# A change to a kernel

A Trainium2 kernel in raw Bass. Each change is traced through the code before it is run; then its result is given, and at the end why.

## The inputs

From the reference program:

~~~python
kernel_name = 'mk_adaln_d1_jaxref_r8_aaa1b8'
~~~

The reference program's inputs, by name, type and shape:

~~~text
L0_attn_resid_pre: float32 [8, 512, 256]
L0_attn_Wq: float32 [2048, 256]
L0_attn_Wk: float32 [2048, 256]
L0_attn_Wv: float32 [2048, 256]
L0_attn_Wo: float32 [256, 2048]
L0_ffn_w_gate: float32 [256, 1024]
L0_ffn_w_up: float32 [256, 1024]
L0_ffn_w_down: float32 [1024, 256]
L0_c: float32 [8, 256]
L0_wmod: float32 [256, 1536]
~~~

## The kernel

This version passes the check below. Parts that the changes do not touch are left out, as marked.

~~~python
import math
from contextlib import ExitStack
import numpy as np
import concourse.bass as bass
from concourse import mybir
F32 = mybir.dt.float32
F32R = mybir.dt.float32r
BF16 = mybir.dt.bfloat16
F16 = mybir.dt.float16
ACT = mybir.ActivationFunctionType
ALU = mybir.AluOpType
P = 128
B, S, D = 8, 512, 256
H, DH = 16, 128
HD = H * DH
I = 1024
KT = D // P
TT = S // P
GROUP = 4
CT = I // P // GROUP
LN_EPS = 1e-5
CLIP = 1024.0
MASKED = -1e30
SA, CA, GA, SB, CB, GB = range(6)
SLOPE = [float(np.float32((2 ** (-2 ** (-(math.log2(H) - 3)))) ** (h + 1))) for h in range(H)]
AREA = {3: 0, 2: 512, 0: 896, 1: 1024}
BANKS = [[3], [2, 0], [1]]
BANK_COLS = [(0, 512), (512, 1024), (1024, 1280)]
BLOCK_ORDER = [3, 2, 0, 1]
WIDTH = {i: P * (i + 1) for i in range(TT)}
TRI = 1280
BLOCKS_DONE = [1, 3, 4]
PLACES = 13
HALF_AT = {i: 3 * i * P for i in range(TT)}
PROB_SCALE = 2.0 ** 15
def wait_alone(eng, semaphore, value):
    eng.wait_ge(semaphore, value)
    eng.nop(nofuse=True)
def split_passes(hi_l, lo_l, hi_r, lo_r):
    return [(hi_l, hi_r), (hi_l, lo_r), (lo_l, hi_r)]
RING = 6
LAST = B - 1
HEADS = B * H
BEHIND = 2
def slot_uses(g):
# ... lines 46 to 50 left out
    if h == H - 2 and b < LAST:
        uses += [("ln", b + 1, k) for k in range(KT)]
    if ahead:
        uses += [("q", g + 1), ("k", g + 1)]
    if h == H - 2 and b == LAST:
        uses += [("x1", B, k) for k in range(KT)]
    return uses + ([("v", g + 1)] if ahead else [])
USES = [("ln", 0, 0), ("ln", 0, 1), ("q", 0), ("k", 0), ("v", 0)] + sum([slot_uses(g) for g in range(HEADS)], []) \
    + [("z", HEADS - 2), ("h2", 0, 0), ("h2", 0, 1), ("z", HEADS - 1)]
USE = {use: n for n, use in enumerate(USES)}
COPIED = {use: n + 1 for n, use in enumerate([use for use in USES if use[0] in ("z", "q", "k", "v")])}
BASE = 16512
SBUF_END = 229344
KEPT = [("mods", 448), ("hT_hi", 4096), ("hT_lo", 4096), ("xin", 4096), ("h_full", 4096),
        ("wv_hi", 16384), ("wv_lo", 16384)]
ATTENTION = [("wq_hi", 16384), ("wq_lo", 16384), ("wk_hi", 16384), ("wk_lo", 16384), ("wo_hi", 16384), ("wo_lo", 16384),
# ... lines 67 to 69 left out
def offsets(start, sizes):
    at = {}
    for name, size in sizes:
        at[name] = start
        start += size
    return at, start
KEPT_AT, ATTENTION_FROM = offsets(BASE, KEPT)
ATTENTION_AT, SMALL_FROM = offsets(ATTENTION_FROM, ATTENTION)
X1_FIRST_AT = ATTENTION_AT["wq_hi"]
GATE_UP_STAGE_AT = [X1_FIRST_AT + 4096 * (1 + n) for n in range(4)]
MLP_FROM = X1_FIRST_AT + 4096
class Shelf:
    def __init__(self, nc, start):
        self.nc, self.at = nc, start
    def put(self, name, shape, dt):
        size = {F32: 4, F32R: 4, F16: 2, BF16: 2}[dt] * math.prod(shape[1:])
        t = self.nc.alloc_sbuf_tensor_at(name, shape, dt, offset=self.at)
        self.at += -(-size // 32) * 32
        return t
def attention_phase(nc, x, cT, wmod, wqT, wkT, wvT, woT, wg, wu, attn_T, mods, shared):
    with ExitStack() as ctx:
        small = Shelf(nc, SMALL_FROM)
        def at(name, shape, dt):
            return nc.alloc_sbuf_tensor_at(name, shape, dt, offset=ATTENTION_AT[name])
        def over(name, start, shape, dt=F32):
            return nc.alloc_sbuf_tensor_at(name, shape, dt, offset=start)
        def sem(name):
            return ctx.enter_context(nc.semaphore(name))
# ... lines 98 to 115 left out
        x1_first = shared["x1_first"]
        raw = [over("wq_raw", ATTENTION_AT["wq_lo"], [P, KT, HD]), over("wk_raw", ATTENTION_AT["wk_lo"], [P, KT, HD]),
               over("wv_raw", KEPT_AT["wv_lo"], [P, KT, HD]), over("wo_raw", ATTENTION_AT["wo_lo"], [P, H, D])]
        MOD_CHUNKS = 3
        mod_stage = [h_full, over("stage_zT", ATTENTION_AT["zT_hi"], [P, KT, 512]), h_full]
        c_sb = small.put("c_sb", [P, KT, B], F32)
        c_exp = small.put("c_exp", [P, KT, B], F32)
        c_silu = small.put("c_silu", [P, KT, B], F32)
        mod_sign = small.put("mod_sign", [P, 2, B], F32)
        mod_abs = small.put("mod_abs", [P, 2, B], F32)
        mod_ln = small.put("mod_ln", [P, 4], F32)
        gate_now = small.put("gate_now", [P, KT], F32)
        neg_max = small.put("neg_max", [P, TT], F32)
        row_sum = small.put("row_sum", [P, TT], F32)
        row_inv = small.put("row_inv", [P, TT], F32)
        bn = small.put("bn", [P, TT, 6], F32)
        mv = small.put("mv", [P, TT, 2], F32)
        var_eps = small.put("var_eps", [P, TT], F32)
        minus_half = small.put("minus_half", [P, TT], F32)
        rstd = small.put("rstd", [P, TT], F32)
        neg_mean = small.put("neg_mean", [P, TT], F32)
        shift = small.put("shift", [P, TT], F32)
        out_ps = [ctx.enter_context(nc.psum_tensor(f"out_ps{i}", [P, S], F32)) for i in range(KT)]
        ring = [ctx.enter_context(nc.psum_tensor(f"ring{i}", [P, 512], F32)) for i in range(RING)]
        weights_in = [sem(f"weights_in{i}") for i in range(16)]
        mod_staged = [sem(f"mod_staged{i}") for i in range(MOD_CHUNKS)]
        mods_summed = sem("mods_summed")
        c_loaded = sem("c_loaded")
        weights_hi = sem("weights_hi")
        weights_lo = [sem("weights_lo_vector"), sem("weights_lo_gpsimd")]
        mods_copied = sem("mods_copied")
        x_half_loaded = sem("x_half_loaded")
        c_exp_done = sem("c_exp_done")
        c_steps = sem("c_steps")
        c_ready = sem("c_ready")
        mods_steps = sem("mods_steps")
        constants = sem("constants")
        x_loaded = sem("x_loaded")
        stats_steps = sem("stats_steps")
        stats_ready = sem("stats_ready")
        norm_steps = sem("norm_steps")
        x_normed = sem("x_normed")
        mod_picked = sem("mod_picked")
        hT_hi = sem("hT_hi")
        hT_ready = sem("hT_ready")
        ring_filled = sem("ring_filled")
        ring_hi = sem("ring_hi")
        ring_freed = sem("ring_freed")
        max_ready = sem("max_ready")
        exp_done = sem("exp_done")
        inv_ready = sem("inv_ready")
        probs_ready = sem("probs_ready")
        half_hi_ready = sem("half_hi_ready")
        half_lo_ready = sem("half_lo_ready")
        turned_hi_landed = sem("turned_hi_landed")
        turned_lo_landed = sem("turned_lo_landed")
        pT_hi_ready = sem("pT_hi_ready")
        pT_lo_ready = sem("pT_lo_ready")
        out_summed = sem("out_summed")
        gate_picked = sem("gate_picked")
        out_taken = sem("out_taken")
        attn_loaded = sem("attn_loaded")
        gate_up_staged = [sem(f"gate_up_staged{i}") for i in range(4)]
        gate_up_hi = sem("gate_up_hi")
        weights = [(wqT, wq), (wkT, wk), (wvT, wv), (woT, wo)]
        W_ORDER = [(w, c) for c in range(2) for w in range(3)] + [(3, 0)] + [(w, 2) for w in range(3)] + [(3, 1)]
        W_ORDER += [(w, 3) for w in range(3)] + [(3, 2), (3, 3)]
        CHUNK = {use: n for n, use in enumerate(W_ORDER)}
        HI_IN_SLOT = {0: (7, 8, 9), 1: (10, 11, 12), 2: (13,), 3: (14,), 8: (15,)}
        LO_ON = [int(n in (2, 5, 6, 9, 12)) for n in range(len(W_ORDER))]
        LO_IN_SLOT = {g: HI_IN_SLOT[g] for g in range(3)}
        LO_PIECE = {**{3 + a: (14, a) for a in range(4)}, **{9 + a: (15, a) for a in range(4)}}
        GATE_STEPS = [(k, step) for k in (GA, GB) for step in range(4)] + [(CB, 4)]
        def lo_done(n):
            return weights_lo[LO_ON[n]], LO_ON[:n + 1].count(LO_ON[n])
        gate_up_stage = [over(f"gate_up_stage{n}", GATE_UP_STAGE_AT[n], [P, 1024])[:, :] for n in range(4)]
        gate_up_chunks = [(w, k, 1024 * m) for m, w in enumerate((wg, wu)) for k in range(KT)]
        def gate_up_chunk(n, s):
            _, k, start = gate_up_chunks[n]
            return wv[s][:, k, start:start + 1024]
        def chunk_of(t, n):
            w, c = W_ORDER[n]
            return t[w][:, 4 * c:4 * c + 4, :] if w == 3 else t[w][:, :, c * 512:(c + 1) * 512]
        def weight_chunk(n, s):
            return chunk_of([t[s] for _, t in weights], n)
        def weight_source(n):
            w, c = W_ORDER[n]
            src = weights[w][0]
            if w == 3:
                return src[:, c * 1024:(c + 1) * 1024].rearrange("p (a n) -> p a n", a=4)
            return src.rearrange("p (k n) -> p k n", k=KT)[:, :, c * 512:(c + 1) * 512]
        def ring_as(use, like):
            bank = ring[USE[use] % RING]
            return bank[:, :].rearrange("p (t n) -> p t n", t=2) if len(like.shape) == 3 else bank[:, 0:like.shape[1]]
        def slope_scale(g):
            return 1.0 / (math.sqrt(DH) * SLOPE[g % H])
        def v_part(s, n):
            return v[s][:, n // 2 % 2, 2 * (n % 2):2 * (n % 2) + 2, :]
        block = ctx.enter_context(nc.Block())
        @block.sync
        def _(sp):
# ... lines 217 to 219 left out
            sp.dma_start(xin[:, 2:4, :], x0[:, 2:4, :]).then_inc(x_loaded, 16)
            for n in range(len(W_ORDER)):
                for m in {0: (0,), 10: (1,), 11: (2,)}.get(n, ()):
                    if m == 2:
                        sp.wait_ge(hT_ready, KT)
                    sp.dma_start(mod_stage[m][:, :, :], wmod[:, :, m * 512:(m + 1) * 512]).then_inc(mod_staged[m], 16)
                sp.dma_start(chunk_of(raw, n), weight_source(n)).then_inc(weights_in[n], 16)
            def turn(s, landed):
                sp.dma_start_transpose(turned[s][:, :, :], half[s][:, :]).then_inc(landed, 16)
# ... lines 229 to 237 left out
            def store_attention(b, src):
                sp.wait_ge(out_taken, KT * (b + 2))
                sp.dma_start(attn_T[b].rearrange("(k p) n -> p k n", p=P), src[:, :, :]).then_inc(out_T_free, 16)
            def load_x(b):
                sp.wait_ge(hT_ready, KT * b)
                sp.dma_start(xin[:, :, :], x[b % B].rearrange("(t p) d -> p t d", p=P)).then_inc(x_loaded, 16)
            for g in range(HEADS):
# ... lines 245 to 252 left out
                if g == HEADS - 1:
                    sp.wait_ge(ring_filled, USE["k", HEADS - 1] + 1)
                    for n, (w, k, _) in enumerate(gate_up_chunks):
                        sp.dma_start(gate_up_stage[n], w[:, k * 1024:(k + 1) * 1024]).then_inc(gate_up_staged[n], 16)
# ... lines 257 to 259 left out
        def _(pool):
# ... lines 261 to 273 left out
            pool.affine_select(out=diag, in_=diag, compare_op=ALU.is_ge, fill=MASKED, base=0,
                               pattern=[[-1, P]], channel_multiplier=1).then_inc(constants, 1)
            def layernorm_scale(count):
                wait_alone(pool, stats_ready, count)
                pool.tensor_scalar(var_eps[:, :], mv[:, :, 1], LN_EPS, 1.0, ALU.add, ALU.mult).then_inc(norm_steps, 1)
                pool.tensor_scalar(neg_mean[:, :], mv[:, :, 0], -1.0, 1.0, ALU.mult, ALU.mult).then_inc(norm_steps, 1)
                pool.wait_ge(norm_steps, 4 * count - 2)
                pool.tensor_tensor(rstd[:, :], var_eps[:, :], minus_half[:, :], ALU.pow).then_inc(norm_steps, 1)
                pool.wait_ge(norm_steps, 4 * count - 1)
                pool.tensor_tensor(shift[:, :], neg_mean[:, :], rstd[:, :], ALU.mult).then_inc(norm_steps, 1)
                wait_alone(pool, norm_steps, 4 * count)
            def layernorm(tiles, src=xin):
                for t in tiles:
                    pool.tensor_scalar(xin[:, t, :], src[:, t, :], rstd[:, t:t + 1], shift[:, t:t + 1],
                                       ALU.mult, ALU.add).then_inc(x_normed, 1)
            def slot(g):
                b, h = divmod(g, H)
                for n, i in enumerate(BLOCK_ORDER):
                    if n in (0, 3):
                        wait_alone(pool, inv_ready, g * 2 + (1 if n == 0 else 2))
                    blk = probs[:, AREA[i]:AREA[i] + WIDTH[i]]
                    pool.tensor_scalar(blk, blk, row_inv[:, n:n + 1], PROB_SCALE, ALU.mult, ALU.mult).then_inc(probs_ready, 1)
                if g > 0:
                    pool.wait_ge(turned_lo_landed, 16 * g)
                for n, i in enumerate(BLOCK_ORDER):
                    pool.wait_ge(half_hi_ready, g * TT + n + 1)
                    cols = slice(HALF_AT[i], HALF_AT[i] + WIDTH[i])
                    pool.tensor_tensor(half[1][:, cols], probs[:, AREA[i]:AREA[i] + WIDTH[i]], half[0][:, cols],
                                       ALU.subtract).then_inc(half_lo_ready, 1)
                if b < LAST and h == 9:
                    layernorm_scale(b + 2)
                if b < LAST and 10 <= h < 10 + TT:
                    layernorm([h - 10])
                if b < LAST and h == H - 2:
                    h_lo(b + 2, [0])
                for n in LO_IN_SLOT.get(g, ()):
                    weight_lo(n)
            def h_lo(count, ks=range(KT)):
                for k in ks:
                    pool.wait_ge(hT_hi, KT * (count - 1) + k + 1)
                    pool.tensor_tensor(hT[1][:, k, :], h_full[:, k, :], hT[0][:, k, :].bitcast(F32),
                                       ALU.subtract).then_inc(hT_ready, 1)
            def weight_lo(n):
                if LO_ON[n] == 1:
                    pool.wait_ge(weights_hi, n + 1)
                    pool.tensor_tensor(weight_chunk(n, 1), chunk_of(raw, n), weight_chunk(n, 0).bitcast(F32),
                                       ALU.subtract).then_inc(weights_lo[1], 1)
            def gate_up_lo(n):
                pool.wait_ge(gate_up_hi, n + 1)
                pool.tensor_tensor(gate_up_chunk(n, 1), gate_up_stage[n], gate_up_chunk(n, 0).bitcast(F32), ALU.subtract)
            layernorm_scale(1)
            pool.wait_ge(ring_freed, USE["ln", 0, 1] + 1)
            h_lo(1, [1])
            for n in range(7):
                weight_lo(n)
            for g in range(HEADS):
                slot(g)
            gate_up_lo(0)
            layernorm_scale(B + 1)
            layernorm(range(TT), x1_first)
            gate_up_lo(2)
            h_lo(B + 1, [0])
        @block.scalar
        def _(act):
            act.wait_ge(c_loaded, 16)
            act.activation(c_exp[:, :, :], c_sb[:, :, :], ACT.Exp, scale=-1.0).then_inc(c_exp_done, 1)
            def weight_hi(ns):
                for n in ns:
                    act.wait_ge(weights_in[n], 16)
                    act.copy(weight_chunk(n, 0), chunk_of(raw, n)).then_inc(weights_hi, 1)
            def hi(use, dst, scale=1.0):
                act.wait_ge(ring_filled, USE[use] + 1)
                act.activation(dst, ring_as(use, dst), ACT.Copy, scale=scale).then_inc(ring_hi, 1)
            def gate_up_his(n):
                act.wait_ge(gate_up_staged[n], 16)
                act.copy(gate_up_chunk(n, 0), gate_up_stage[n]).then_inc(gate_up_hi, 1)
            def h_hi(kind, b):
                for k in range(KT):
                    act.wait_ge(ring_freed, USE[kind, b, k] + 1)
                    act.copy(hT[0][:, k, :], h_full[:, k, :]).then_inc(hT_hi, 1)
            def half_hi(g, n):
                i = BLOCK_ORDER[n]
                if n == 0 and g > 0:
                    act.wait_ge(turned_hi_landed, 16 * g)
                act.wait_ge(probs_ready, g * TT + n + 1)
                act.copy(half[0][:, HALF_AT[i]:HALF_AT[i] + WIDTH[i]],
                         probs[:, AREA[i]:AREA[i] + WIDTH[i]]).then_inc(half_hi_ready, 1)
            def pT_hi(heads):
                act.wait_ge(turned_hi_landed, 16 * heads)
                act.activation(pT[0][:, :, :], turned[0][:, :, :], ACT.Copy,
                               scale=1.0 / PROB_SCALE).then_inc(pT_hi_ready, 1)
            def pick_gates(b):
                act.wait_ge(out_taken, KT * (b + 1))
                act.copy(gate_now[:, :], mods[:, 2 * GA:2 * GA + 2, b]).then_inc(gate_picked, 1)
            def take_out(b, dst):
                act.wait_ge(out_summed, b + 1)
                act.wait_ge(out_T_free, 16 * b + 16)
                act.wait_ge(gate_picked, b + 1)
                for k in range(KT):
                    act.activation(dst[:, k, :], out_ps[k][:, :], ACT.Copy, scale=gate_now[:, k:k + 1]).then_inc(out_taken, 1)
            def slot(g):
                b, h = divmod(g, H)
                ahead = g + 1 < HEADS
                if h == BEHIND:
                    if b > 0:
                        take_out(b - 1, out_T)
                        pick_gates(b)
                if g == H - 1:
                    act.wait_ge(mods_steps, 1 + len(GATE_STEPS))
                    pick_gates(0)
                for n, i in enumerate(BLOCK_ORDER):
                    blk = probs[:, AREA[i]:AREA[i] + WIDTH[i]]
                    act.wait_ge(max_ready, g * TT + n + 1)
                    act.activation(blk, blk, ACT.Exp, bias=neg_max[:, i:i + 1], scale=-1.0,
                                   accum_out=row_sum[:, n:n + 1]).then_inc(exp_done, 1)
                    if g >= BEHIND and n == 2:
                        hi(("z", g - BEHIND), zT[0][:, :])
                if ahead:
                    hi(("q", g + 1), qT[0][:, :], slope_scale(g + 1))
                half_hi(g, 0)
                if ahead:
                    hi(("k", g + 1), kT[0][:, :])
                for n in range(1, TT):
                    half_hi(g, n)
                if ahead:
                    hi(("v", g + 1), v_part(0, g + 1))
                if b < LAST and h == H - 2:
                    h_hi("ln", b + 1)
                if g > 0:
                    pT_hi(g)
                weight_hi(HI_IN_SLOT.get(g, ()))
            act.wait_ge(norm_steps, 4)
            for t in (2, 3):
                act.activation(xin[:, t, :], xin[:, t, :], ACT.Identity, bias=shift[:, t:t + 1],
                               scale=rstd[:, t:t + 1]).then_inc(x_normed, 1)
            weight_hi([0, 1])
            act.wait_ge(mod_picked, 2)
            for k in (1, 0):
                use = ("ln", 0, k)
                act.wait_ge(ring_filled, USE[use] + 1)
                if k == 0:
                    act.wait_ge(ring_freed, USE[use] + 1)
                act.activation(hT[0][:, k, :], ring[USE[use] % RING][:, :], ACT.Identity, bias=mod_ln[:, 2 + k:3 + k],
                               scale=mod_ln[:, k:k + 1]).then_inc(hT_hi, 1)
            weight_hi([2, 3, 4])
            hi(("q", 0), qT[0][:, :], slope_scale(0))
            weight_hi([5])
            hi(("k", 0), kT[0][:, :])
            hi(("v", 0), v_part(0, 0))
            weight_hi([6])
            for g in range(HEADS):
                slot(g)
            gate_up_his(0)
            gate_up_his(1)
            hi(("z", HEADS - 2), zT[0][:, :])
            pT_hi(HEADS)
            gate_up_his(2)
            gate_up_his(3)
            h_hi("h2", 0)
            hi(("z", HEADS - 1), zT[0][:, :])
            take_out(LAST, out_T_last)
        @block.vector
        def _(dve):
            dve.wait_ge(c_exp_done, 1)
            dve.tensor_scalar(c_exp[:, :, :], c_exp[:, :, :], 1.0, None, ALU.add).then_inc(c_steps, 1)
            dve.wait_ge(c_steps, 1)
            dve.reciprocal(c_exp[:, :, :], c_exp[:, :, :]).then_inc(c_steps, 1)
            dve.wait_ge(c_steps, 2)
            dve.tensor_tensor(c_silu[:, :, :], c_sb[:, :, :], c_exp[:, :, :], ALU.mult).then_inc(c_ready, 1)
            def weight_lo(n):
                if LO_ON[n] == 0:
                    dve.wait_ge(weights_hi, n + 1)
                    dve.tensor_tensor(weight_chunk(n, 1), chunk_of(raw, n), weight_chunk(n, 0).bitcast(F32),
                                      ALU.subtract).then_inc(weights_lo[0], 1)
            def weight_lo_piece(n, a):
                dve.wait_ge(weights_hi, n + 1)
                op = dve.tensor_tensor(weight_chunk(n, 1)[:, a, :], chunk_of(raw, n)[:, a, :],
                                       weight_chunk(n, 0)[:, a, :].bitcast(F32), ALU.subtract)
                if a == 3:
                    op.then_inc(weights_lo[0], 1)
            def statistics(count, tiles=range(TT), src=xin):
                if tiles[0] == 0:
                    dve.wait_ge(x_loaded, 16 * count)
                for t in tiles:
                    dve.bn_stats(bn[:, t, :], src[:, t, :]).then_inc(stats_steps, 1)
            def mean_and_variance(count):
                wait_alone(dve, stats_steps, TT * count)
                for t in range(TT):
                    last = dve.bn_aggr(mv[:, t, :], bn[:, t, :])
                last.then_inc(stats_ready, 1)
            dve.wait_ge(x_half_loaded, 16)
            for t in range(TT):
                if t == 2:
                    dve.wait_ge(x_loaded, 16)
                dve.bn_stats(bn[:, t, :], xin[:, t, :]).then_inc(stats_steps, 1)
            mean_and_variance(1)
            dve.wait_ge(norm_steps, 4)
            for t in (0, 1):
                dve.tensor_scalar(xin[:, t, :], xin[:, t, :], rstd[:, t:t + 1], shift[:, t:t + 1],
                                  ALU.mult, ALU.add).then_inc(x_normed, 1)
            weight_lo(0)
            dve.wait_ge(mods_summed, 1)
            dve.wait_ge(constants, 4)
            dve.tensor_copy(mods[:, 0:4, 0:B], out_ps[0][:, 0:4 * B].rearrange("p (m b) -> p m b", b=B)).then_inc(mods_copied, 1)
            dve.wait_ge(mods_copied, 1)
            m = mods[:, 2 * CA:2 * CA + 2, 0:B]
            dve.tensor_scalar(m, m, 1.0, None, ALU.add).then_inc(mods_steps, 1)
            dve.wait_ge(mods_steps, 1)
            def take_second_mods():
                dve.wait_ge(mods_summed, MOD_CHUNKS)
                dve.tensor_copy(mods[:, 4:12, 0:B],
                                out_ps[1][:, 4 * B:12 * B].rearrange("p (m b) -> p m b", b=B)).then_inc(out_taken, KT)
            def gate_step(n):
                k, step = GATE_STEPS[n]
                m = mods[:, 2 * k:2 * k + 2, 0:B]
                if n == 0:
                    dve.wait_ge(out_taken, KT)
                else:
                    dve.wait_ge(mods_steps, 1 + n)
                if step == 0:
                    op = dve.tensor_scalar(mod_sign[:, :, :], m, 0.0, 2.0, ALU.is_ge, ALU.mult)
                elif step == 1:
                    op = dve.scalar_tensor_tensor(out=mod_abs[:, :, :], in0=m, scalar=-1.0, in1=m, op0=ALU.mult, op1=ALU.max)
                elif step == 2:
                    op = dve.tensor_scalar(mod_abs[:, :, :], mod_abs[:, :, :], 0.25, None, ALU.max)
                elif step == 3:
                    op = dve.scalar_tensor_tensor(out=m, in0=mod_sign[:, :, :], scalar=-1.0, in1=mod_abs[:, :, :],
                                                  op0=ALU.add, op1=ALU.mult)
                else:
                    op = dve.tensor_scalar(m, m, 1.0, None, ALU.add)
                op.then_inc(mods_steps, 1)
            def gate_up_lo(n):
                dve.wait_ge(gate_up_hi, n + 1)
                dve.tensor_tensor(gate_up_chunk(n, 1), gate_up_stage[n], gate_up_chunk(n, 0).bitcast(F32), ALU.subtract)
            def first_residual():
                dve.wait_ge(x_loaded, 16 * (B + 1))
                for n in range(KT):
                    use = ("x1", B, n)
                    dve.wait_ge(ring_filled, USE[use] + 1)
                    dve.tensor_tensor(x1_first[:, 2 * n:2 * n + 2, :], ring[USE[use] % RING][:, :].rearrange("p (t d) -> p t d", t=2),
                                      xin[:, 2 * n:2 * n + 2, :], ALU.add).then_inc(ring_freed, 1)
            def modulate(kind, b, count, factor=CA, shift_by=SA):
                dve.tensor_copy(mod_ln[:, 0:2], mods[:, 2 * factor:2 * factor + 2, b]).then_inc(mod_picked, 1)
                dve.tensor_copy(mod_ln[:, 2:4], mods[:, 2 * shift_by:2 * shift_by + 2, b]).then_inc(mod_picked, 1)
                dve.wait_ge(mod_picked, 2 * count)
                for k in range(KT):
                    use = (kind, b, k)
                    dve.wait_ge(ring_filled, USE[use] + 1)
                    if kind == "ln" and b == 0 and k == 1:
                        dve.wait_ge(hT_hi, 1)
                    dve.tensor_scalar(h_full[:, k, :], ring[USE[use] % RING][:, :], mod_ln[:, k:k + 1],
                                      mod_ln[:, 2 + k:3 + k], ALU.mult, ALU.add).then_inc(ring_freed, 1)
            def lo(use, parts, scale=None):
                dve.wait_ge(ring_hi, COPIED[use])
                if scale is None:
                    dve.tensor_tensor(parts[1], ring_as(use, parts[1]), parts[0].bitcast(F32),
                                      ALU.subtract).then_inc(ring_freed, 1)
                else:
                    dve.scalar_tensor_tensor(out=parts[1], in0=ring_as(use, parts[1]), scalar=scale,
                                             in1=parts[0].bitcast(F32), op0=ALU.mult,
                                             op1=ALU.subtract).then_inc(ring_freed, 1)
            def h_lo(count, k):
                dve.wait_ge(hT_hi, KT * (count - 1) + k + 1)
                dve.tensor_tensor(hT[1][:, k, :], h_full[:, k, :], hT[0][:, k, :].bitcast(F32),
                                  ALU.subtract).then_inc(hT_ready, 1)
            def pT_lo(heads):
                dve.wait_ge(turned_lo_landed, 16 * heads)
                dve.tensor_scalar(pT[1][:, :, :], turned[1][:, :, :], 1.0 / PROB_SCALE, None,
                                  ALU.mult).then_inc(pT_lo_ready, 1)
            def slot(g):
                b, h = divmod(g, H)
                limit = CLIP / SLOPE[h]
                ahead = g + 1 < HEADS
                for n, (start, end) in enumerate(BANK_COLS):
                    use = ("s", g, n)
                    if g > 0:
                        dve.wait_ge(half_lo_ready, g * TT - TT + BLOCKS_DONE[n])
                    dve.wait_ge(ring_filled, USE[use] + 1)
                    dve.tensor_scalar(probs[:, start:end], ring[USE[use] % RING][:, 0:end - start],
                                      limit, -limit, ALU.min, ALU.max).then_inc(ring_freed, 1)
                    wait_alone(dve, ring_freed, USE[use] + 1)
                    for i in BANKS[n]:
                        blk = probs[:, AREA[i]:AREA[i] + WIDTH[i]]
                        dve.tensor_tensor_reduce(blk, blk, key_rel[:, S - WIDTH[i]:S], -SLOPE[h], 3e38,
                                                 ALU.add, ALU.min, neg_max[:, i:i + 1]).then_inc(max_ready, 1)
                dve.wait_ge(exp_done, g * TT + 3)
                dve.reciprocal(row_inv[:, 0:3], row_sum[:, 0:3]).then_inc(inv_ready, 1)
                if g >= BEHIND:
                    lo(("z", g - BEHIND), [t[:, :] for t in zT])
                dve.wait_ge(exp_done, g * TT + TT)
                dve.reciprocal(row_inv[:, 3:4], row_sum[:, 3:4]).then_inc(inv_ready, 1)
                if h == H - 2 and b < LAST:
                    dve.wait_ge(out_T_free, 16 * b + 16)
                    modulate("ln", b + 1, b + 2)
                if ahead:
                    lo(("q", g + 1), [t[:, :] for t in qT], slope_scale(g + 1))
                    lo(("k", g + 1), [t[:, :] for t in kT])
                if g > 0:
                    pT_lo(g)
                if h == H - 2 and b == LAST:
                    first_residual()
                if g == HEADS - 1:
                    dve.wait_ge(ring_freed, USE["x1", B, 1] + 1)
                    statistics(B + 1, src=x1_first)
                    mean_and_variance(B + 1)
                if ahead:
                    lo(("v", g + 1), [v_part(s, g + 1) for s in range(2)])
                if h == H - 2 and b < LAST:
                    h_lo(b + 2, 1)
                if g == 1:
                    take_second_mods()
                for n in LO_IN_SLOT.get(g, ()):
                    weight_lo(n)
                if g in LO_PIECE:
                    weight_lo_piece(*LO_PIECE[g])
                if 3 <= g < 3 + len(GATE_STEPS):
                    gate_step(g - 3)
                if 5 <= h < 5 + TT and b < LAST:
                    statistics(b + 2, [h - 5])
                if h == 5 + TT and b < LAST:
                    mean_and_variance(b + 2)
            modulate("ln", 0, 1)
            dve.wait_ge(hT_hi, KT)
            h_lo(1, 0)
            for n in (1, 3, 4):
                weight_lo(n)
            lo(("q", 0), [t[:, :] for t in qT], slope_scale(0))
            lo(("k", 0), [t[:, :] for t in kT])
            lo(("v", 0), [v_part(s, 0) for s in range(2)])
            dve.wait_ge(constants, 6)
            for g in range(HEADS):
                slot(g)
            gate_up_lo(1)
            lo(("z", HEADS - 2), [t[:, :] for t in zT])
            pT_lo(HEADS)
            modulate("h2", 0, B + 1, CB, SB)
            gate_up_lo(3)
            lo(("z", HEADS - 1), [t[:, :] for t in zT])
            h_lo(B + 1, 1)
        @block.tensor
        def _(pe):
            pe.wait_ge(constants, 5)
            def sum_mods(n):
                pe.wait_ge(mod_staged[n], 16)
                if n == 0:
                    pe.wait_ge(c_ready, 1)
                w = mod_stage[n]
                for t in range(4):
                    m = 4 * n + t
                    for k in range(KT):
                        mm = pe.matmul(out_ps[min(n, 1)][:, m * B:(m + 1) * B], w[:, k, t * P:(t + 1) * P],
                                       c_silu[:, k, :], start=(k == 0), stop=(k == KT - 1))
                mm.then_inc(mods_summed, 1)
            def await_weight(w, g):
                if g < H and g % 4 == 0:
                    semaphore, count = lo_done(CHUNK[w, g // 4])
                    pe.wait_ge(semaphore, count)
            def accumulate(out, terms):
                for n, (l, r) in enumerate(terms):
                    mm = pe.matmul(out, l, r, start=(n == 0), stop=(n == len(terms) - 1))
                return mm
            def claim(use):
                n = USE[use]
                if n >= RING:
                    pe.wait_ge(ring_freed, n - RING + 1)
                return ring[n % RING]
            def turn_first_attention():
                pe.wait_ge(attn_loaded, 16)
                for n in range(KT):
                    bank = claim(("x1", B, n))
                    for t in range(2):
                        for k in range(KT):
                            mm = pe.transpose(bank[:, t * D + k * P:t * D + (k + 1) * P],
                                              h_full[:, k, (2 * n + t) * P:(2 * n + t + 1) * P], ident[:, :])
                    mm.then_inc(ring_filled, 1)
            def turn_x(kind, b, count):
                for k in range(KT):
                    bank = claim((kind, b, k))
                    for t in range(TT):
                        if k == 0 and count > 1:
                            pe.wait_ge(x_normed, TT * (count - 1) + t + 1)
                        elif k == 0 and t == 0:
                            pe.wait_ge(x_normed, TT)
                        mm = pe.transpose(bank[:, t * P:(t + 1) * P], xin[:, t, k * P:(k + 1) * P], ident[:, :])
                    mm.then_inc(ring_filled, 1)
            def project(kind, w, g):
                await_weight("qk".index(kind), g)
                bank = claim((kind, g))
                cols = slice(g % H * DH, (g % H + 1) * DH)
                terms = []
                for k in range(KT):
                    terms += split_passes(w[0][:, k, cols], w[1][:, k, cols], hT[0][:, k, :], hT[1][:, k, :])
                accumulate(bank[:, :], terms).then_inc(ring_filled, 1)
# ... lines 667 to 679 left out
            def scores(g):
                pe.wait_ge(ring_freed, USE["k", g] + 1)
                for n, blocks in enumerate(BANKS):
                    bank = claim(("s", g, n))
# ... lines 684 to 700 left out
            def project_out(g):
                b, h = divmod(g, H)
                await_weight(3, g)
                pe.wait_ge(ring_freed, USE["z", g] + 1)
                if h == 0:
                    pe.wait_ge(out_taken, KT * (b + 1))
# ... lines 707 to 714 left out
            def slot(g):
                b, h = divmod(g, H)
                ahead = g + 1 < HEADS
                scores(g)
                if g >= BEHIND:
                    attend(g - BEHIND)
                if h == H - 2 and b < LAST:
                    turn_x("ln", b + 1, b + 2)
                if h == H - 1 and ahead:
                    pe.wait_ge(hT_ready, KT * (b + 2))
                if ahead:
                    project("q", wq, g + 1)
                    project("k", wk, g + 1)
                if h == H - 2 and b == LAST:
                    turn_first_attention()
                if ahead:
                    project_v(g + 1)
                if g + 1 < MOD_CHUNKS:
                    sum_mods(g + 1)
                if g >= BEHIND:
                    project_out(g - BEHIND)
            sum_mods(0)
            turn_x("ln", 0, 1)
            pe.wait_ge(hT_ready, KT)
            project("q", wq, 0)
# ... lines 740 to 748 left out
def mlp_phase(nc, x, attn_T, wd_in, out, mods, shared):
    UNITS = CT * GROUP
    with ExitStack() as ctx:
        sb = Shelf(nc, MLP_FROM).put
        def sem(name):
            return ctx.enter_context(nc.semaphore(name))
        def ps(name):
            return ctx.enter_context(nc.psum_tensor(name, [P, 512], F32))
# ... lines 757 to 816 left out
        def part(n, s):
            return wd[s][:, :, :].rearrange("p a n -> p (a n)")[:, n * 1024:(n + 1) * 1024]
        def unit_no(b, c, j):
            return b * UNITS + c * GROUP + j
        def turn_no(b):
            return b * 2 * KT if isinstance(b, int) and b < 2 else 2 * 2 * KT + (b - 2) * 3 * KT
        out_T_free = shared["out_T_free"]
        block = ctx.enter_context(nc.Block())
        @block.sync
        def _(sp):
            def load(b, after=True):
                if after:
                    sp.wait_ge(x1_ready, KT * (b - 1))
                sp.dma_start(x2[:, :, :], x[bass.ds(b, 1)].rearrange("o (t p) d -> p (o t) d", p=P)).then_inc(x_loaded, 16)
                sp.dma_start(attn_in[:, :, :], attn_T[bass.ds(b, 1)].rearrange("o (k p) n -> p (o k) n", p=P))\
                  .then_inc(attn_loaded, 16)
            def store(b):
                sp.wait_ge(y_ready, KT * (b + 1))
                sp.dma_start(out[bass.ds(b, 1)].rearrange("o (t p) d -> p (o t) d", p=P), y_out[:, :, :]).then_inc(stored, 16)
# ... lines 836 to 847 left out
        def _(pool):
# ... lines 849 to 853 left out
            def layernorm_scale(b):
                wait_alone(pool, stats_ready, b)
                pool.tensor_scalar(var_eps[:, :], mv[:, :, 1], LN_EPS, 1.0, ALU.add, ALU.mult).then_inc(norm_steps, 1)
                pool.tensor_scalar(neg_mean[:, :], mv[:, :, 0], -1.0, 1.0, ALU.mult, ALU.mult).then_inc(norm_steps, 1)
                pool.wait_ge(norm_steps, 4 * b - 2)
                pool.tensor_tensor(rstd[:, :], var_eps[:, :], minus_half[:, :], ALU.pow).then_inc(norm_steps, 1)
                pool.wait_ge(norm_steps, 4 * b - 1)
                pool.tensor_tensor(shift[:, :], neg_mean[:, :], rstd[:, :], ALU.mult).then_inc(norm_steps, 1)
            def kept_lo(b, c, units=range(GROUP)):
                for j in units:
                    pool.wait_ge(kept_hi, unit_no(b, c, j) + 1)
                    pool.tensor_tensor(kept[c][1][:, j, :], hid[c][:, j, :], kept[c][0][:, j, :].bitcast(F32),
                                       ALU.subtract).then_inc(kept_ready, 1)
            def batch(b, first=False, last=False):
                if not first:
                    kept_lo(b - 1, 1, range(2))
                if not last:
                    layernorm_scale(b + 1)
                if not first:
                    kept_lo(b - 1, 1, range(2, GROUP))
                kept_lo(b, 0)
            for n in range(2):
                pool.wait_ge(stage_hi, n + 1)
                pool.tensor_tensor(part(n, 1), stage[n], part(n, 0).bitcast(F32), ALU.subtract).then_inc(down_weights_ready, 1)
            batch(0, first=True)
            for b in range(1, B - 1):
# ... lines 880 to 884 left out
            def weight_hi(ns):
                for n in ns:
                    act.wait_ge(staged[n], 16)
                    act.copy(part(n, 0), stage[n]).then_inc(stage_hi, 1)
            def normalize(b):
                act.wait_ge(norm_steps, 4 * b)
                for t in range(TT):
                    act.activation(x1_hat[:, t, :], x1[:, bass.ds(b - 1, 1), t, :].rearrange("p o d -> p (o d)"), ACT.Identity,
                                   bias=shift[:, t:t + 1], scale=rstd[:, t:t + 1]).then_inc(x1_normed, 1)
            def modulate(b, turn):
                act.wait_ge(mod_picked, 2 * b)
                for k in range(KT):
                    act.wait_ge(turned, turn + k + 1)
                    act.activation(h2_full[:, k, :], turn_ps[k][:, :], ACT.Identity, bias=mod_ln[:, 2 + k:3 + k],
                                   scale=mod_ln[:, k:k + 1]).then_inc(h2_full_ready, 1)
            def h_hi(b):
                for k in range(KT):
                    act.wait_ge(h2_full_ready, KT * (b - 1) + k + 1)
                    act.copy(h2T[0][:, k, :], h2_full[:, k, :]).then_inc(h2_hi, 1)
            def silu_of(b, c, j):
                act.wait_ge(unit_done, unit_no(b, c, j) + 1)
                act.activation(silu[j % 2][:, :], gate_ps[j % 2][:, :], ACT.Silu).then_inc(silu_done, 1)
            def magnitude(b, c, j):
                act.wait_ge(hid_ready, unit_no(b, c, j) + 1)
                act.activation(mag[c][:, j, :], hid[c][:, j, :], ACT.Abs).then_inc(mag_ready, 1)
            def unit(b, c, j):
                silu_of(b, c, j)
                magnitude(b, c, j)
            def kept_his(b, c):
                for j in range(GROUP):
                    act.wait_ge(kept_full, unit_no(b, c, j) + 1)
                    act.copy(kept[c][0][:, j, :], hid[c][:, j, :]).then_inc(kept_hi, 1)
# ... lines 917 to 964 left out
        def _(dve):
            def x1_of(b, rows):
                if isinstance(b, int) and b == 0:
                    return x1_first[:, rows, :]
                return x1[:, bass.ds(b - 1, 1), rows, :].rearrange("p o t d -> p (o t) d")
            def residual(b, turn):
                dve.wait_ge(x_loaded, 16 * b)
                for k in range(KT):
                    dve.wait_ge(turned, turn + k + 1)
                    dve.tensor_tensor(x1_of(b, slice(2 * k, 2 * k + 2)), turn_ps[k][:, :].rearrange("p (t d) -> p t d", t=2),
                                      x2[:, 2 * k:2 * k + 2, :], ALU.add).then_inc(x1_ready, 1)
            def statistics(b):
                wait_alone(dve, x1_ready, KT * b)
                for t in range(TT):
                    dve.bn_stats(bn[:, t, :], x1[:, bass.ds(b - 1, 1), t, :].rearrange("p o d -> p (o d)")).then_inc(stats_steps, 1)
                wait_alone(dve, stats_steps, TT * b)
                for t in range(TT):
                    last = dve.bn_aggr(mv[:, t, :], bn[:, t, :])
                last.then_inc(stats_ready, 1)
            def pick_mods(b, after=True):
                if after:
                    dve.wait_ge(h2_full_ready, KT * (b - 1))
                dve.tensor_copy(mod_ln[:, 0:2], mods[:, 2 * CB:2 * CB + 2, bass.ds(b, 1)].rearrange("p m o -> p (m o)"))\
                   .then_inc(mod_picked, 1)
                dve.tensor_copy(mod_ln[:, 2:4], mods[:, 2 * SB:2 * SB + 2, bass.ds(b, 1)].rearrange("p m o -> p (m o)"))\
                   .then_inc(mod_picked, 1)
            def h_lo(b):
                for k in range(KT):
                    dve.wait_ge(h2_hi, KT * (b - 1) + k + 1)
                    dve.tensor_tensor(h2T[1][:, k, :], h2_full[:, k, :], h2T[0][:, k, :].bitcast(F32),
                                      ALU.subtract).then_inc(h2_ready, 1)
            def hidden(b, c, j, reused=True):
                dve.wait_ge(silu_done, unit_no(b, c, j) + 1)
                if reused:
                    dve.wait_ge(kept_ready, unit_no(b - 1, c, j) + 1)
                dve.tensor_tensor(hid[c][:, j, :], up_ps[j % 2][:, :], silu[j % 2][:, :], ALU.mult).then_inc(hid_ready, 1)
            def compare(b, c, i):
                if i == 0:
                    dve.wait_ge(mag_ready, unit_no(b, c, GROUP))
                at, n = (0, 3, 5)[i], GROUP - 1 - i
                dve.tensor_tensor(beats[:, at:at + n, :], mag[c][:, i:i + 1, :].to_broadcast([P, n, S]),
                                  mag[c][:, i + 1:GROUP, :], ALU.is_ge).then_inc(rank_steps, 1)
            def count_wins(b, c):
                steps = 7 * (b * CT + c)
                dve.wait_ge(rank_steps, steps + 3)
                dve.tensor_tensor(wins[:, 0:2, :], beats[:, 0:4:3, :], beats[:, 1:5:3, :], ALU.add).then_inc(rank_steps, 1)
                dve.tensor_tensor(wins[:, 2:4, :], beats[:, 1:3, :], beats[:, 3:5, :], ALU.add).then_inc(rank_steps, 1)
                dve.wait_ge(rank_steps, steps + 5)
                dve.tensor_tensor(wins[:, 0:4:3, :], wins[:, 0:4:3, :], beats[:, 2:6:3, :], ALU.add).then_inc(rank_steps, 1)
                dve.tensor_tensor(wins[:, 1:3, :], wins[:, 1:3, :], beats[:, 0:6:5, :], ALU.subtract).then_inc(rank_steps, 1)
            def keep(b, c):
                dve.wait_ge(rank_steps, 7 * (b * CT + c) + 7)
                for j, (op, at) in enumerate(((ALU.is_ge, 2.0), (ALU.is_ge, 1.0), (ALU.is_le, 0.0), (ALU.is_le, 1.0))):
                    dve.scalar_tensor_tensor(out=hid[c][:, j, :], in0=wins[:, j, :], scalar=at, in1=hid[c][:, j, :],
                                             op0=op, op1=ALU.mult).then_inc(kept_full, 1)
# ... lines 1020 to 1029 left out
            def final(b, turn, stores=True):
                if stores:
                    dve.wait_ge(stored, 16 * b)
                for k in range(KT):
                    dve.wait_ge(turned, turn + k + 1)
                    dve.tensor_tensor(y_out[:, 2 * k:2 * k + 2, :], turn_ps[k][:, :].rearrange("p (t d) -> p t d", t=2),
                                      x1_of(b, slice(2 * k, 2 * k + 2)), ALU.add).then_inc(y_ready, 1)
            def batch(b, first=False, last=False, y=True, stores=True):
# ... lines 1038 to 1052 left out
                for j in range(GROUP):
                    if j == GROUP - 1 and not last and not first:
                        h_lo(b + 1)
                    hidden(b, 1, j, reused=not first)
                    if j == GROUP - 2 and first:
                        h_lo(b + 1)
                    rank_part(b, 0, j)
            batch(0, first=True, y=False)
# ... lines 1061 to 1071 left out
        def _(pe):
            pe.wait_ge(constants, 3)
            def turn_back(src):
                for n in range(KT):
                    for t in range(2):
                        for k in range(KT):
                            mm = pe.transpose(turn_ps[n][:, t * D + k * P:t * D + (k + 1) * P],
                                              src[:, k, (2 * n + t) * P:(2 * n + t + 1) * P], ident[:, :])
                    mm.then_inc(turned, 1)
            def turn_attn(b):
                pe.wait_ge(attn_loaded, 16 * b)
                turn_back(attn_in)
            def turn_y(b):
                pe.wait_ge(y_scaled, KT * b + KT)
                turn_back(y_T)
            def turn_h(b):
                pe.wait_ge(x1_ready, KT * b)
                pe.wait_ge(x1_normed, TT * b)
                for k in range(KT):
                    for t in range(TT):
                        mm = pe.transpose(turn_ps[k][:, t * P:(t + 1) * P], x1_hat[:, t, k * P:(k + 1) * P], ident[:, :])
                    mm.then_inc(turned, 1)
            def gate_up(b, c, j, reused=True):
# ... lines 1095 to 1097 left out
                for m, (w, bank) in enumerate(((wg, gate_ps[j % 2]), (wu, up_ps[j % 2]))):
                    for k in range(KT):
                        if c == 0 and j == 0 and m == 0 and not (isinstance(b, int) and b == 0):
                            pe.wait_ge(h2_ready, KT * (b - 1) + k + 1)
                        for n, (l, r) in enumerate(split_passes(w[0][:, k, cols], w[1][:, k, cols],
# ... lines 1103 to 1162 left out
def build(nc, x, wqT, wkT, wvT, woT, wg, wu, wd, cT, wmod, out):
    attn_T = nc.dram_tensor("attn_T", (B, D, S), F32, kind="Internal").ap()
    with ExitStack() as ctx:
        ctx.enter_context(nc.sbuf_tensor("arena", [P, (SBUF_END - BASE) // 4], F32))
        def at(name, start, shape, dt):
            return nc.alloc_sbuf_tensor_at(name, shape, dt, offset=start)
        mods = at("mods", KEPT_AT["mods"], [P, 12, B + 1], F32)
        shared = {
# ... lines 1171 to 1175 left out
            "out_T_free": ctx.enter_context(nc.semaphore("out_T_free")),
# ... lines 1177 to 1179 left out
def kernel(**inputs):
    import concourse.bacc as bacc
    from concourse.bass_utils import run_bass_kernel_spmd as run
    def by_partition(w):
        t = w.shape[0] // P
        return w.reshape(t, P, w.shape[1]).transpose(1, 0, 2).reshape(P, t * w.shape[1])
    def grouped(w):
        return w.reshape(w.shape[0], CT, P, GROUP).transpose(0, 1, 3, 2).reshape(w.shape[0], I)
    a = {k: np.asarray(val) for k, val in inputs.items()}
    wd = a["L0_ffn_w_down"].reshape(CT, P, GROUP, D).transpose(1, 0, 2, 3).reshape(P, CT * GROUP * D)
# ... lines 1190 to 1203 left out
    args = [nc.dram_tensor(k, val.shape, F32, kind="ExternalInput").ap() for k, val in arrays.items()]
    out = nc.dram_tensor("out", (B, S, D), F32, kind="ExternalOutput").ap()
    build(nc, *args, out)
    r = run(nc, [arrays], core_ids=[0])
    return r.results[0]["out"]
~~~

## The check

Each version is built for the chip and then run in the instruction-level simulator with its race detector on. The run must end, and the outputs must be finite and agree with the reference within bounds. A version can fail by a data race, a semaphore race, a deadlock, NaN or inf, wrong values, a read of memory that it has not written, or a refusal by the build. The simulator fills memory that was never written with NaN and refuses most reads of bytes that still belong to an earlier tile. The race detector takes semaphore waits and drains, with what follows from them, as order. Queue order serves between TensorE's matmuls and transposes, except in the row-tile case below; on another engine it does not order a compute instruction's write after an earlier compute instruction's read, whatever the distance. It also counts as data races, when nothing orders them, two engines on one PSUM bank and 32-partition quadrant, reads included; two matmuls from different row tiles of one tiling mode into one bank and quadrant; and two Pool instructions in which different Q7 cores both read or both write the same 16 partitions, the cores being counted from each operand's start partition. A wait on an engine's compute instruction covers its earlier compute instructions. Most reads of SBUF or PSUM bytes last written under another tensor's name are refused, padding included.

## Change 1, to the kernel above

~~~diff
--- before.py
+++ after.py
@@ -142,7 +142,7 @@
         mods_summed = sem("mods_summed")
         c_loaded = sem("c_loaded")
         weights_hi = sem("weights_hi")
-        weights_lo = [sem("weights_lo_vector"), sem("weights_lo_gpsimd")]
+        weights_lo = sem("weights_lo")
         mods_copied = sem("mods_copied")
         x_half_loaded = sem("x_half_loaded")
         c_exp_done = sem("c_exp_done")
@@ -181,13 +181,10 @@
         W_ORDER = [(w, c) for c in range(2) for w in range(3)] + [(3, 0)] + [(w, 2) for w in range(3)] + [(3, 1)]
         W_ORDER += [(w, 3) for w in range(3)] + [(3, 2), (3, 3)]
         CHUNK = {use: n for n, use in enumerate(W_ORDER)}
-        HI_IN_SLOT = {0: (7, 8, 9), 1: (10, 11, 12), 2: (13,), 3: (14,), 8: (15,)}
-        LO_ON = [int(n in (2, 5, 6, 9, 12)) for n in range(len(W_ORDER))]
-        LO_IN_SLOT = {g: HI_IN_SLOT[g] for g in range(3)}
-        LO_PIECE = {**{3 + a: (14, a) for a in range(4)}, **{9 + a: (15, a) for a in range(4)}}
+        HI_IN_SLOT = {0: (7, 8), **{g: (8 + g,) for g in range(1, 8)}}
+        LO_IN_SLOT = {0: (5, 6), **{g: (6 + g,) for g in range(1, 10)}}
+        GATE_STEPS_FROM = 10
         GATE_STEPS = [(k, step) for k in (GA, GB) for step in range(4)] + [(CB, 4)]
-        def lo_done(n):
-            return weights_lo[LO_ON[n]], LO_ON[:n + 1].count(LO_ON[n])
         gate_up_stage = [over(f"gate_up_stage{n}", GATE_UP_STAGE_AT[n], [P, 1024])[:, :] for n in range(4)]
         gate_up_chunks = [(w, k, 1024 * m) for m, w in enumerate((wg, wu)) for k in range(KT)]
         def gate_up_chunk(n, s):
@@ -306,26 +303,15 @@
                     layernorm([h - 10])
                 if b < LAST and h == H - 2:
                     h_lo(b + 2, [0])
-                for n in LO_IN_SLOT.get(g, ()):
-                    weight_lo(n)
             def h_lo(count, ks=range(KT)):
                 for k in ks:
                     pool.wait_ge(hT_hi, KT * (count - 1) + k + 1)
                     pool.tensor_tensor(hT[1][:, k, :], h_full[:, k, :], hT[0][:, k, :].bitcast(F32),
                                        ALU.subtract).then_inc(hT_ready, 1)
-            def weight_lo(n):
-                if LO_ON[n] == 1:
-                    pool.wait_ge(weights_hi, n + 1)
-                    pool.tensor_tensor(weight_chunk(n, 1), chunk_of(raw, n), weight_chunk(n, 0).bitcast(F32),
-                                       ALU.subtract).then_inc(weights_lo[1], 1)
             def gate_up_lo(n):
                 pool.wait_ge(gate_up_hi, n + 1)
                 pool.tensor_tensor(gate_up_chunk(n, 1), gate_up_stage[n], gate_up_chunk(n, 0).bitcast(F32), ALU.subtract)
             layernorm_scale(1)
-            pool.wait_ge(ring_freed, USE["ln", 0, 1] + 1)
-            h_lo(1, [1])
-            for n in range(7):
-                weight_lo(n)
             for g in range(HEADS):
                 slot(g)
             gate_up_lo(0)
@@ -379,7 +365,7 @@
                         take_out(b - 1, out_T)
                         pick_gates(b)
                 if g == H - 1:
-                    act.wait_ge(mods_steps, 1 + len(GATE_STEPS))
+                    act.wait_ge(mods_steps, 5)
                     pick_gates(0)
                 for n, i in enumerate(BLOCK_ORDER):
                     blk = probs[:, AREA[i]:AREA[i] + WIDTH[i]]
@@ -441,16 +427,9 @@
             dve.wait_ge(c_steps, 2)
             dve.tensor_tensor(c_silu[:, :, :], c_sb[:, :, :], c_exp[:, :, :], ALU.mult).then_inc(c_ready, 1)
             def weight_lo(n):
-                if LO_ON[n] == 0:
-                    dve.wait_ge(weights_hi, n + 1)
-                    dve.tensor_tensor(weight_chunk(n, 1), chunk_of(raw, n), weight_chunk(n, 0).bitcast(F32),
-                                      ALU.subtract).then_inc(weights_lo[0], 1)
-            def weight_lo_piece(n, a):
                 dve.wait_ge(weights_hi, n + 1)
-                op = dve.tensor_tensor(weight_chunk(n, 1)[:, a, :], chunk_of(raw, n)[:, a, :],
-                                       weight_chunk(n, 0)[:, a, :].bitcast(F32), ALU.subtract)
-                if a == 3:
-                    op.then_inc(weights_lo[0], 1)
+                dve.tensor_tensor(weight_chunk(n, 1), chunk_of(raw, n), weight_chunk(n, 0).bitcast(F32),
+                                  ALU.subtract).then_inc(weights_lo, 1)
             def statistics(count, tiles=range(TT), src=xin):
                 if tiles[0] == 0:
                     dve.wait_ge(x_loaded, 16 * count)
@@ -584,10 +563,8 @@
                     take_second_mods()
                 for n in LO_IN_SLOT.get(g, ()):
                     weight_lo(n)
-                if g in LO_PIECE:
-                    weight_lo_piece(*LO_PIECE[g])
-                if 3 <= g < 3 + len(GATE_STEPS):
-                    gate_step(g - 3)
+                if GATE_STEPS_FROM <= g < GATE_STEPS_FROM + len(GATE_STEPS):
+                    gate_step(g - GATE_STEPS_FROM)
                 if 5 <= h < 5 + TT and b < LAST:
                     statistics(b + 2, [h - 5])
                 if h == 5 + TT and b < LAST:
@@ -595,10 +572,13 @@
             modulate("ln", 0, 1)
             dve.wait_ge(hT_hi, KT)
             h_lo(1, 0)
-            for n in (1, 3, 4):
-                weight_lo(n)
+            h_lo(1, 1)
+            weight_lo(1)
+            weight_lo(2)
             lo(("q", 0), [t[:, :] for t in qT], slope_scale(0))
+            weight_lo(3)
             lo(("k", 0), [t[:, :] for t in kT])
+            weight_lo(4)
             lo(("v", 0), [v_part(s, 0) for s in range(2)])
             dve.wait_ge(constants, 6)
             for g in range(HEADS):
@@ -626,8 +606,7 @@
                 mm.then_inc(mods_summed, 1)
             def await_weight(w, g):
                 if g < H and g % 4 == 0:
-                    semaphore, count = lo_done(CHUNK[w, g // 4])
-                    pe.wait_ge(semaphore, count)
+                    pe.wait_ge(weights_lo, CHUNK[w, g // 4] + 1)
             def accumulate(out, terms):
                 for n, (l, r) in enumerate(terms):
                     mm = pe.matmul(out, l, r, start=(n == 0), stop=(n == len(terms) - 1))
~~~

### Trace

1. The hunks in order.
 - Semaphores: the pair `weights_lo[0/1]` becomes one `weights_lo`.
 - Tables: `HI_IN_SLOT` and `LO_IN_SLOT` are respread, `LO_ON`, `LO_PIECE` and `lo_done` go, and `GATE_STEPS_FROM = 10` is new.
 - Pool: `weight_lo` and its calls go, together with `h_lo(1, [1])` and the wait `ring_freed, USE["ln", 0, 1] + 1`.
 - Scalar: the wait on `mods_steps` at `g == H - 1` falls from 10 to 5.
 - Vector `weight_lo`: handles every chunk whole and increments `weights_lo`; pieces go.
 - Vector slot: gate steps start at slot 10.
 - Vector prologue: `h_lo(1, 1)` is added after `h_lo(1, 0)`, and `weight_lo(1..4)` is placed around the q, k and v `lo` calls.
 - Tensor: `await_weight` waits for `CHUNK + 1`.

2. Does `weights_lo` count correctly? `W_ORDER` is q0,k0,v0,q1,k1,v1,o0,q2,k2,v2,o1,q3,k3,v3,o2,o3, indices 0 to 15. Vector runs `weight_lo(0)` early, 1 to 4 in the prologue, 5 and 6 in slot 0, and 6+g in slots 1 to 9, ending at 15. This is ascending without gaps on one engine, so the value n+1 means chunk n is done. Only Vector increments it, which closes the semaphore-race question.

3. Do the scalar halves come first? The prologue gives 0 to 6, slot 0 gives 7 and 8, slot g gives 8+g, and slot 7 gives 15. Vector slot 1 needs `weights_hi` 8, available from Scalar slot 0. Vector slot 2 needs 9, also slot 0. Vector slot 9 needs 16, from Scalar slot 7. Scalar never waits for `weights_lo`.

4. Can Tensor starve? Query of head 4 in slot 3 needs 4, given in the prologue. Head 8 in slot 7 needs 8, 9 and 10 for q, k and v, given in slots 1 to 3. Head 12 in slot 11 needs 12 to 14, given by slot 7. `project_out(0)` in slot 2 needs 7 (slot 0); output head 4 in slot 6 needs 11 (slot 4); head 8 in slot 10 needs 15 (slot 8); head 12 in slot 14 needs 16 (slot 9). The body of `project_v` is left out, but its chunks 2, 5, 9 and 13 are ready by prologue, slot 0, slot 3 and slot 7. No cycle appears.

5. The prologue waits. Before `lo(("q", 0))`, Vector has done chunks 0 to 2, so q, k and v of head 0 have their low parts. Scalar does 2, 3 and 4 before `hi(("q", 0))`, so `weight_lo(3)` and `weight_lo(4)` are satisfied without depending on later Vector work. SP holds chunk 11 onward behind `hT_ready >= 2`, and Vector gives both increments before any need for chunk 11.

6. Gate steps. Slots 10 to 13 do GA and bring `mods_steps` from 1 to 5. Slots 14 to 17 do GB, and slot 18 does CB. Scalar at slot 15 waits for 5 and reads only `mods[:, 2 * GA:2 * GA + 2, b]`. Vector then writes GB or CB columns, which are disjoint. Step 0 waits for `out_taken` 2, raised in slot 1; `take_out` starts only in slot 18.
 Nobody waits for `mods_steps` 10 now. Does the final read of CB by `modulate("h2", ...)` stay ordered? Later slots contain `wait_alone(dve, ring_freed, ...)` on Vector's own later instructions, and such a wait covers the earlier CB step. That closes it.

7. Raw and low weights share bytes, as in `wq_raw` over `wq_lo`. Each chunk is read as raw and overwritten under the low name by the same instruction, and the DMA is covered through `weights_in` and `weights_hi`. Whole chunks are plain tensor operands in SBUF, legal for Vector. Space does not change.

8. The moved `h_lo(1, 1)` reads `h_full[:, 1, :]` and `hT[0][:, 1, :]`, and writes `hT[1][:, 1, :]`. The second operand is the first Scalar result, since Scalar runs `for k in (1, 0)`, so `hT_hi >= 1` covers it.
 Who writes `h_full[:, 1, :]`? Vector itself, in `modulate("ln", 0, 1)` at k=1, which increments `ring_freed` to 2. The removed Pool code waited for `USE["ln", 0, 1] + 1`, which is 2.

9. Does the remaining wait imply that completion? Scalar's k=1 activation reads the ring bank and raises `hT_hi` to 1 before Vector's k=1 write may start. Scalar's k=0 activation waits for `ring_freed, USE[use] + 1` with `USE["ln", 0, 0]` = 0, hence 1. That covers only Vector's k=0 write. So `hT_hi` = 2 can be reached while the k=1 `tensor_scalar` is unfinished.
 For `h_lo(1, 0)` this is enough. For `h_lo(1, 1)` its own `hT_hi >= 2` adds nothing, and no wait on `hT_ready` or `ring_freed` lies between.

10. What orders write and read then? Queue position alone, with one 512-element Vector operation, `h_lo(1, 0)`, between. The Trainium skill's VectorE page says the pipeline drain does not make a same-engine read-after-write safe, and that one intervening operation removed the stale read in the measured cases. Hence the values probably come out right on silicon. The detector, however, takes semaphore waits and drains as order and grants queue order to TensorE. The later batches have this edge: `h_hi` waits for `ring_freed` of each k before raising `hT_hi`. Only the prologue lacks it.

11. Remaining places. `hT_ready` now gets both first increments from Vector, and the consumers wait for 2. Reuse of `h_full` by `mod_stage[2]` waits for `hT_ready` 2, which covers both reads. Pool's later writes to `hT[1][:, 0, :]` wait through `hT_hi`, behind the Tensor reads.

12. Weighing: the counts, slots and gate steps hold. One hazard remains, the unwaited Vector read of `h_full[:, 1, :]` after Vector's own write. It exists on every schedule, but one full operation separates the pair, and whether that distance satisfies the detector is not settled by the printed lines. The forecast is a data race there, with a pass nearly as likely.

Verdict before the run: it fails with a data race (chance of passing: 45 in 100).

### Result

The version failed with a data race.

~~~text
RaceCondition: Single-core race (core 0)
READ(h_full_56) without proper synchronization with prior op WRITE(h_full_56) which is DVE instruction #20, but this READ is only synchronized with DVE instructions through #19.
Prior Instruction I-6909 : DVE TensorScalarPtr wait:S[hT_hi]>=1 out=[dt.float32@h_full_56_set+512:[[1024, 128], [1, 512]]] in=[dt.float32@ring1_set:[[512, 128], [1, 512]], dt.float32@mod_ln_92_set+1:[[4, 128], [1, 1]], dt.float32@mod_ln_92_set+3:[[4, 128], [1, 1]]] op0=AluOpType.mult reverse0=False op1=AluOpType.add reverse1=False apply_transpose=False is_tensor_scalar_addr=False is_scalar_tensor_tensor=False is_tensor_tensor_scan=False negate_second_output=False  update:S[ring_freed]++1
Current Instruction I-6914 : DVE TensorTensor wait:S[hT_hi]>=2 out=[dt.float32r@hT_lo_54_set+512:[[1024, 128], [1, 512]]] in=[dt.float32@h_full_56_set+512:[[1024, 128], [1, 512]], dt.float32@hT_hi_53_set+512:[[1024, 128], [1, 512]]] op=AluOpType.subtract  update:S[hT_ready]++1
~~~

## Trying a fix

Steps 8 to 10 found this fault. The WRITE is instruction #20, I-6909, the `modulate` write at k = 1; the READ is I-6914, `h_lo(1, 1)`, whose `hT_hi` >= 2 orders Vector only through #19. The removed Pool wait for `ring_freed` >= 2 must return on Vector.

~~~diff
--- before.py
+++ after.py
@@ -573,4 +573,5 @@
             dve.wait_ge(hT_hi, KT)
             h_lo(1, 0)
+            dve.wait_ge(ring_freed, USE["ln", 0, 1] + 1)
             h_lo(1, 1)
             weight_lo(1)
~~~

`USE["ln", 0, 1] + 1` is 2, and the k = 1 `tensor_scalar` itself raises `ring_freed` to 2, so the wait covers its write of `h_full[:, 1, :]`. That increment is earlier on the same engine, so no deadlock arises. The next increment, from `lo(("q", 0), ...)`, follows the wait, and no count changes. The remaining risk is a later fault that this early stop hid, in the gate steps or the weight counts; both recount cleanly. Chance of passing: 89 in 100.

The patched version passed the check.

The run confirms that one Vector wait for `ring_freed` 2 removes the race and that the early stop hid no second failure; the patched version was not run on a chip. The patch cures the fault and gives up no part of the change. The text before the run says the wait "must return on Vector"; that is too strict, since Scalar's k=0 activation could instead wait for `ring_freed` 2: the k=1 write needs only `hT_hi` 1, so no deadlock follows, and `hT_hi` 2 would then cover that write. No other printed place needs mending.

## Why change 1 failed

The rule comes from the check: on Vector, order needs a semaphore wait or a drain, and queue position does not count. In the passing kernel Pool made this read behind `pool.wait_ge(ring_freed, USE["ln", 0, 1] + 1)`, which the change deleted with the call.

For a chip it is unclear: the Trainium skill's VectorE page reports staleness removed by one intervening operation in the cases measured, and this pair was not run there.

The trace in hindsight. Step 9 decided it, and it holds. The open doubt of steps 10 and 12, whether one operation in between satisfies the detector, is settled: it does not.

Step 4 leaned on one left-out body, that of `project_v`, for where its chunks are awaited. The patched version keeps the same chunk tables and passes, which agrees with the finding of no cycle. The trace named no second fault, and the run showed none.

To carry over. When a read moves to the engine that wrote the bytes and the old engine's wait is deleted, trace each remaining wait back to the exact write it proves. A count reached through another engine may cover only an earlier write, as with Scalar's `(1, 0)` order here.
